# A change to a kernel

A Trainium2 kernel in Tile for eight cores. Each change is traced through the code before it is run; then its result is given, and at the end why.

## The inputs

From the reference program:

~~~python
kernel_name = 'mk_decoder_postln_d1_seqx_r8_10f5de'
~~~

The reference program's inputs, by name, type and shape, before any split over the cores:

~~~text
x: bfloat16 [16, 128, 128]
ctx_1024: bfloat16 [16, 77, 128]
L0_attn_W1: bfloat16 [128, 128]
L0_attn_W2: bfloat16 [128, 128]
L0_attn_W3: bfloat16 [128, 128]
L0_attn_Wo: bfloat16 [128, 128]
L0_xattn_Wq: bfloat16 [128, 128]
L0_ffn_gate_w: bfloat16 [128, 8]
L0_ffn_w1s: bfloat16 [8, 128, 512]
L0_ffn_w2s: bfloat16 [8, 512, 128]
L0_ffn_w3s: bfloat16 [8, 128, 512]
~~~

## The kernel

This version passes the check below.

~~~python
import math
import numpy as np
import ml_dtypes
import concourse.bass as bass
import concourse.tile as tile
from concourse import mybir
from concourse.replica_groups import get_cc_xor_peer_info
BF = mybir.dt.bfloat16
F32 = mybir.dt.float32
HF = mybir.dt.float16
U32 = mybir.dt.uint32
ACTF = mybir.ActivationFunctionType
ALU = mybir.AluOpType
AX = mybir.AxisListType
POOL = mybir.EngineType.Pool
PE = mybir.EngineType.PE
ACT = mybir.EngineType.Activation
DVE = mybir.EngineType.DVE
NB = 2
S = 128
D = 128
LK = 77
NE = 8
EPS = 1e-5
C_PM, C_MK, C_BM, C_I16, C_IO = 0, 128, 206, 214, 230
C_N = 238
def input_shard_spec():
    cores = ("core_a", "core_b", "hbm")
    return {"x": (cores, None, None), "ctx_1024": (cores, None, None)}
def _consts():
    t = np.zeros((128, C_N), np.float32)
    for c in range(8):
        for r in range(16):
            t[8 * r + c, C_PM + 16 * c + r] = 1.0
        t[16 * c:16 * c + 16, C_BM + c] = 1.0
    for p in range(128):
        t[p, C_I16 + p % 16] = 1.0
    t[:, C_IO:C_IO + 8] = np.arange(8)
    q = np.arange(128)[:, None]
    k = np.arange(LK)[None, :]
    t[:, C_MK:C_MK + LK] = np.where(k <= q, 0.0, -1e30)
    rope = np.zeros((128, 256), np.float32)
    inv = 1.0 / 10000.0 ** (np.arange(0, 16, 2, dtype=np.float32) / 16)
    pos = np.arange(128, dtype=np.float32)
    fr = np.repeat(pos[:, None] * inv[None, :], 2, axis=-1)
    cos, sin = np.cos(fr), np.sin(fr)
    order = np.array([8 * r + c for c in range(8) for r in range(16)])
    cosT, sinT = cos[order].T, sin[order].T
    for g in range(2):
        for blk in range(4):
            rows = slice(64 * g + 16 * blk, 64 * g + 16 * blk + 16)
            rope[rows, 0:128] = cosT if blk < 2 else sinT
            rope[rows, 128:256] = cosT if blk % 2 == 0 else sinT
    return t, rope
def kernel(tc: tile.TileContext, ins: dict, outs: list) -> None:
    nc = tc.nc
    out = outs[0]
    tab, rope = _consts()
    cdram = nc.inline_tensor(tab.astype(ml_dtypes.bfloat16), name="ktab")
    rdram = nc.inline_tensor(rope.astype(np.float16), name="krope")
    recv = nc.dram_tensor("recv", [NB, 8, 128, D], BF)
    import contextlib
    with contextlib.ExitStack() as st:
        sb = st.enter_context(tc.sbuf_pool(name="sb", bufs=1))
        wk = st.enter_context(tc.sbuf_pool(name="wk", bufs=3))
        pp = st.enter_context(tc.tile_pool(name="ps", bufs=1, space=bass.MemoryType.PSUM))
        tiles = _loads(tc, nc, ins, sb, cdram, rdram, recv)
        cc = st.enter_context(tc.collective(replica_groups=[list(range(8))], shared_outs=[recv[:]], sems=NB))
        with tc.manual_schedule(engines={PE, ACT, DVE, POOL}):
            mine = _compute(tc, nc, ins, sb, wk, pp, tiles)
        for b in range(NB):
            nc.scalar.dma_start(out=out[b], in_=mine[:, b])
        ndma = 4
        for arm in tc.SwitchCoreId(engines=[POOL], n=128):
            rank = arm.logical % 8
            if rank == 0:
                cc.wait_entry_barrier(synchronizes=[recv[:]])
                for b in range(NB):
                    cc.wait_inc(cc.sems[b], 7 * ndma, acquire=[recv[b]])
            else:
                peer = get_cc_xor_peer_info(arm.logical, rank)
                bits = [i for i in range(16) if peer.peer_dma_mask >> i & 1]
                k = (rank * ndma) % len(bits)
                use = (bits + bits)[k:k + ndma]
                mask = sum(1 << i for i in use)
                for b in range(NB):
                    cc.remote_dma(recv[b, rank], mine[:, b], remote_sem=cc.sems[b],
                                  pid=peer.peer_pid, routing_id=peer.peer_routing_id, dma_engine_mask=mask)
        orr = out.rearrange("(r b) (q s) h -> b r q (s h)", b=NB, q=16)
        for b in range(NB):
            nc.sync.dma_start(out=orr[b][1:8], in_=recv[b, 1:8].rearrange("r (q s) h -> r q (s h)", q=16))
def _loads(tc, nc, ins, sb, cdram, rdram, recv):
    def T(name, shape, dt):
        return sb.tile(shape, dt, name=name)
    xs = T("xs", [128, NB, D], BF)
    ct = T("ct", [128, C_N], BF)
    rt = T("rt", [128, 256], HF)
    w1, w2, w3, wo, wq = (T(n, [128, 128], BF) for n in ("w1", "w2", "w3", "wo", "wq"))
    cx = T("cx", [LK, NB, D], BF)
    gw = T("gw", [128, NE], BF)
    fw1 = T("fw1", [128, NE, 512], BF)
    fw3 = T("fw3", [128, NE, 512], BF)
    fw2 = T("fw2", [128, NE, 4, 128], BF)
    ident = T("ident", [128, 128], BF)
    R = T("R", [128, 8, 2, 16], BF)
    nm = [T(f"nm{b}", [128, 2, 64], BF) for b in range(NB)]
    vaug = [T(f"vaug{b}", [128, 8, 32], HF) for b in range(NB)]
    epst = T("epst", [128, 1], F32)
    half = T("half", [128, 1], F32)
    nc.sync.dma_start(out=w1[:], in_=ins["L0_attn_W1"][:, :])
    nc.scalar.dma_start(out=w2[:], in_=ins["L0_attn_W2"][:, :])
    nc.sync.dma_start(out=xs[:], in_=ins["x"].rearrange("b s e -> s b e"))
    nc.scalar.preload_act_table_set("natural_log_exp_and_others")
    nc.scalar.dma_start(out=w3[:], in_=ins["L0_attn_W3"][:, :])
    nc.sync.dma_start(out=rt[:], in_=rdram[:])
    nc.scalar.dma_start(out=ct[:], in_=cdram[:])
    nc.sync.dma_start(out=cx[:], in_=ins["ctx_1024"].rearrange("b s e -> s b e"))
    zero = T("zero", [128, 256], BF)
    nc.vector.memset(zero[:], 0.0)
    for b in range(NB):
        nc.sync.dma_start(out=recv[b, 1:8].rearrange("r (q s) h -> (r q) (s h)", q=64)[:, 0:256].rearrange("(j p) f -> p j f", p=64),
                          in_=zero[0:64].unsqueeze(1).to_broadcast([64, 7, 256]))
    return xs, ct, rt, w1, w2, w3, wo, wq, cx, gw, fw1, fw3, fw2, ident, R, nm, vaug, epst, half
def _compute(tc, nc, ins, sb, wk, pp, tiles):
    mm = nc.tensor.matmul
    V, A, G_ = nc.vector, nc.scalar, nc.gpsimd
    def ps(name, shape, bank, dt=F32):
        return pp.tile(shape, dt, name=name, offset=bank * 2048)
    def T(name, shape, dt):
        return sb.tile(shape, dt, name=name)
    (xs, ct, rt, w1, w2, w3, wo, wq, cx, gw, fw1, fw3, fw2, ident, R, nm, vaug, epst, half) = tiles
    w1r = ins["L0_ffn_w1s"].rearrange("e h i -> h e i")
    w3r = ins["L0_ffn_w3s"].rearrange("e h i -> h e i")
    w2r = ins["L0_ffn_w2s"].rearrange("e (p j) h -> p e j h", j=4)
    G_.memset(ident[:], 0.0)
    G_.affine_select(out=ident[:], in_=ident[:], compare_op=ALU.not_equal, fill=1.0, base=0,
                     pattern=[[-1, 128]], channel_multiplier=1)
    G_.dma_start(out=wq[:], in_=ins["L0_xattn_Wq"][:, :])
    G_.dma_start(out=wo[:], in_=ins["L0_attn_Wo"][:, :])
    G_.dma_start(out=gw[:], in_=ins["L0_ffn_gate_w"][:, :])
    for lo in (0, 4):
        nc.sync.dma_start(out=fw1[:, lo:lo + 4], in_=w1r[:, lo:lo + 4])
        nc.sync.dma_start(out=fw3[:, lo:lo + 4], in_=w3r[:, lo:lo + 4])
        nc.sync.dma_start(out=fw2[:, lo:lo + 4], in_=w2r[:, lo:lo + 4])
    V.memset(epst[:], EPS)
    V.memset(half[:], -0.5)
    for b in range(NB):
        V.memset(nm[b][:], 0.0)
        V.memset(vaug[b][:], 1.0)
    idv = ident[:].rearrange("p (c d two) -> p c d two", c=8, two=2)
    R1 = R[:, :, 1].rearrange("p c (d two) -> p c d two", two=2)
    V.tensor_copy(R[:, :, 0], ident[:].rearrange("p (c d) -> p c d", c=8))
    V.tensor_scalar(R1[:, :, :, 0], idv[:, :, :, 1], -1.0, None, ALU.mult)
    V.tensor_copy(R1[:, :, :, 1], idv[:, :, :, 0])
    wcq_p = ps("wcq_p", [128, 8, 2, 2, 16], 7)
    wck_p = ps("wck_p", [128, 8, 2, 32], 0)
    for t in range(2):
        mm(wcq_p[:, :, t], lhsT=w1[:], rhs=R[:, :, t].unsqueeze(2).to_broadcast([128, 8, 2, 16]),
           start=True, stop=True)
    mm(wck_p[:], lhsT=w2[:], rhs=R[:].rearrange("p c t d -> p c (t d)").unsqueeze(2).to_broadcast([128, 8, 2, 32]),
       start=True, stop=True)
    xT_p = ps("xT_p", [128, 4, 128], 6)
    for b in range(NB):
        mm(xT_p[:, b], lhsT=xs[:, b], rhs=ident[:], start=True, stop=True)
    mm(xT_p[:, 2], lhsT=w3[:], rhs=ident[:], start=True, stop=True)
    wc = T("wc", [128, 2, 8, 64], BF)
    xT = T("xT", [128, NB, 128], BF)
    w3T = T("w3T", [128, 128], BF)
    A.copy(wc[:, 0].rearrange("p c m -> p (c m)"), wcq_p[:].rearrange("p c t u d -> p (c t u d)"))
    V.tensor_copy(wc[:, 1].rearrange("p c m -> p (c m)"), wck_p[:].rearrange("p c u m -> p (c u m)"))
    A.copy(xT[:], xT_p[:, 0:2])
    A.copy(w3T[:], xT_p[:, 2])
    qk = [ps(f"qk{b}", [128, 2, 4, 8, 16], 2 + 2 * b) for b in range(NB)]
    def proj(b, w):
        for c in range(8):
            for g in range(2):
                mm(qk[b][64 * g:64 * g + 64, w, :, c, :], lhsT=wc[:, w, c], rhs=xT[:, b, 64 * g:64 * g + 64],
                   start=(c == 0), stop=(c == 7), skip_group_check=True)
    for w in range(2):
        proj(0, w)
    vt_p = ps("vt_p", [128, 512], 7)
    mm(vt_p[:, 0:256], lhsT=w3T[:], rhs=xT[:].rearrange("p b s -> p (b s)"), start=True, stop=True)
    for w in range(2):
        proj(1, w)
    wst = T("wst", [128, 6], F32)
    wmv = T("wmv", [128, 2], F32)
    wqc = T("wqc", [128, 128], HF)
    V.bn_stats(wst[:], wq[:])
    V.bn_aggr(wmv[:], wst[:])
    V.tensor_scalar(wqc[:], wq[:], wmv[:, 0:1], None, ALU.subtract)
    prep = ps("prep", [128, 3, 128], 6)
    mm(prep[:, 0], lhsT=wo[:], rhs=ident[:], start=True, stop=True)
    mm(prep[:, 1], lhsT=wq[:], rhs=ident[:], start=True, stop=True)
    mm(prep[:, 2], lhsT=wq[:], rhs=wqc[:], start=True, stop=True)
    ctx_p = vt_p[:, 256:256 + NB * LK].rearrange("p (b k) -> p b k", b=NB)
    for b in range(NB):
        mm(ctx_p[:, b], lhsT=cx[:, b], rhs=ident[0:LK, 0:LK], start=True, stop=True)
    tq = rt[:, 0:128].unsqueeze(1).to_broadcast([128, 4, 128])
    tk = rt[:, 128:256].unsqueeze(1).to_broadcast([128, 4, 128])
    qs = [T(f"q{b}", [128, 4, 128], HF) for b in range(NB)]
    ks = [T(f"k{b}", [128, 4, 128], HF) for b in range(NB)]
    raw = [[T(f"raw{b}{w}", [128, 4, 128], HF) for w in range(2)] for b in range(NB)]
    flat = lambda b, w: qk[b][:, w].rearrange("p i c r -> p i (c r)")
    vt = T("vt", [128, NB, 8, 16], HF)
    V.tensor_tensor(qs[0][:], flat(0, 0), tq, ALU.mult)
    A.copy(raw[0][1][:], flat(0, 1))
    V.tensor_tensor(ks[0][:], raw[0][1][:], tk, ALU.mult)
    A.copy(vt[:].rearrange("p b h r -> p (b h r)"), vt_p[:, 0:256])
    for w in range(2):
        A.copy(raw[1][w][:], flat(1, w))
    vexp = [T(f"vexp{b}", [128, 8, 8, 16], HF) for b in range(NB)]
    for b in range(NB):
        G_.tensor_tensor(
            vexp[b][:], vt[:, b].unsqueeze(2).to_broadcast([128, 8, 8, 16]),
            ct[:, C_BM:C_BM + 8].unsqueeze(1).unsqueeze(3).to_broadcast([128, 8, 8, 16]), ALU.mult)
    s_p = [ps(f"s{b}", [128, 2, 4, 128], 2 * b) for b in range(NB)]
    def scores(b):
        for i in range(4):
            for g in range(2):
                sl = slice(64 * g, 64 * g + 64)
                mm(s_p[b][:, g, i], lhsT=qs[b][sl, i], rhs=ks[b][sl, i], start=True, stop=True)
    def rmax(b, g):
        V.tensor_reduce(nm[b][:, g, 0:4], s_p[b][:, g], axis=AX.X, op=ALU.max, negate=True)
    wT = T("wT", [128, 2, 128], BF)
    Gs = T("Gs", [128, 128], HF)
    ctxT = T("ctxT", [128, NB, LK], BF)
    GC = T("GC", [128, NB, LK], HF)
    vx = T("vx", [LK, NB, D], HF)
    wop = T("wop", [128, 128], BF)
    A.copy(ctxT[:], ctx_p)
    A.copy(wT[:], prep[:, 0:2])
    A.mul(Gs[:], prep[:, 2], 1.0 / math.sqrt(D))
    scores(0)
    V.tensor_tensor(qs[1][:], raw[1][0][:], tq, ALU.mult)
    rmax(0, 0)
    V.tensor_tensor(ks[1][:], raw[1][1][:], tk, ALU.mult)
    rmax(0, 1)
    t_p = [ps(f"t{b}", [128, 2, 4, 128], 4 if b == 0 else 0) for b in range(NB)]
    pb = [None, None]
    nt = [T(f"nt{b}", [128, 128], BF) for b in range(NB)]
    E = [T(f"e{b}", [128, 2, 4, 128], HF) for b in range(NB)]
    def scoresT(b):
        for i in range(4):
            for g in range(2):
                sl = slice(64 * g, 64 * g + 64)
                mm(t_p[b][:, g, i], lhsT=ks[b][sl, i], rhs=qs[b][sl, i], start=(i == 0), stop=False,
                   skip_group_check=True)
    def nmT(b, g):
        sl = slice(64 * g, 64 * g + 64)
        mm(pb[b][sl, 0:128], lhsT=nm[b][:, g], rhs=ident[:], start=True, stop=True)
        A.copy(nt[b][sl], pb[b][sl, 0:128])
    def addmax(b, g):
        sl = slice(64 * g, 64 * g + 64)
        for i in range(4):
            sel = ident[sl, 64 * g + i:64 * g + i + 1].to_broadcast([64, 128])
            mm(t_p[b][:, g, i], lhsT=sel, rhs=nt[b][sl, :], start=False, stop=True, skip_group_check=True)
        A.activation(E[b][:, g], t_p[b][:, g], ACTF.Exp, scale=1.0 / math.sqrt(8.0))
    def vmm(b):
        for h in range(8):
            mm(pb[b][:, 128 + 16 * h:144 + 16 * h], lhsT=vexp[b][:, h].rearrange("p c r -> p (c r)"),
               rhs=ct[:, C_I16:C_I16 + 16], start=True, stop=True)
        A.copy(vaug[b][:, :, 0:16], pb[b][:, 128:256].rearrange("p (h d) -> p h d", h=8))
    pb[0] = ps("pb0", [128, 512], 6)
    scores(1)
    scoresT(0)
    nmT(0, 0)
    gc_p = vt_p[:, 0:NB * LK].rearrange("p (b k) -> p b k", b=NB)
    mm(gc_p, lhsT=Gs[:], rhs=ctxT[:], start=True, stop=True)
    mm(vt_p[:, 256:384], lhsT=ct[:, C_PM:C_PM + 128], rhs=wT[:, 0], start=True, stop=True)
    addmax(0, 0)
    A.copy(GC[:], gc_p)
    A.copy(wop[:], vt_p[:, 256:384])
    nmT(0, 1)
    rmax(1, 0)
    rmax(1, 1)
    addmax(0, 1)
    vmm(0)
    for b in range(NB):
        mm(vt_p[0:LK, 128 * b:128 * b + 128], lhsT=ctxT[:, b], rhs=wT[:, 1], start=True, stop=True)
    A.copy(vx[:], vt_p[0:LK, 0:256].rearrange("p (b d) -> p b d", b=NB))
    pb[1] = ps("pb1", [128, 512], 7)
    scoresT(1)
    for g in range(2):
        nmT(1, g)
    pa = [ps(f"pa{b}", [128, 512], 2 + b) for b in range(NB)]
    x2b = [T(f"x2b{b}", [128, 128], HF) for b in range(NB)]
    x2T = T("x2T", [128, NB, 128], HF)
    comb = [T(f"cm{b}", [128, NE], F32) for b in range(NB)]
    def chain(b):
        o_p = pb[b][:, 256:512].rearrange("p (h d) -> p h d", h=8)
        tl = lambda n, shape, dt: T(f"{n}{b}", shape, dt)
        z, zT_p = pa[b][:, 0:128], pa[b][:, 128:256]
        sc = pb[b][:, 0:LK]
        for h in range(8):
            mm(o_p[:, h, 0:17], lhsT=E[b][:, h // 4, h % 4], rhs=vaug[b][:, h, 0:17], start=True, stop=True)
        mm(z, lhsT=ident[:], rhs=xs[:, b], start=True, stop=False, skip_group_check=True)
        mm(zT_p, lhsT=xs[:, b], rhs=ident[:], start=False, stop=False, skip_group_check=True)
        mm(sc, lhsT=ident[:], rhs=ct[:, C_MK:C_MK + LK], start=True, stop=False)
        yield
        ri = tl("ri", [128, 8], F32)
        o2 = tl("o2", [128, 128], HF)
        V.reciprocal(ri[:], o_p[:, :, 16])
        V.tensor_tensor(o2[:].rearrange("p (h d) -> p h d", h=8), o_p[:, :, 0:16],
                        ri[:].unsqueeze(2).to_broadcast([128, 8, 16]), ALU.mult)
        yield
        zT = tl("zT", [128, 128], HF)
        mm(zT_p, lhsT=o2[:], rhs=wop[:], start=False, stop=True, skip_group_check=True)
        mm(z, lhsT=wop[:], rhs=o2[:], start=False, stop=True, skip_group_check=True)
        A.copy(zT[:], zT_p)
        s6, mv, lg, rs = (tl("sa", [128, 6], F32), tl("ma", [128, 2], F32), tl("la", [128, 1], F32),
                          tl("ra", [128, 1], F32))
        V.bn_stats(s6[:], z)
        V.bn_aggr(mv[:], s6[:])
        yield
        mm(sc, lhsT=zT[:], rhs=GC[:, b], start=False, stop=True)
        A.activation(lg[:], mv[:, 1:2], ACTF.Ln, bias=epst[:, 0:1])
        A.activation(rs[:], lg[:], ACTF.Exp, scale=-0.5)
        yield
        mx = tl("mx", [128, 1], F32)
        nx = tl("nx", [128, 1], F32)
        V.tensor_reduce(mx[:], sc, axis=AX.X, op=ALU.max, negate=True)
        V.tensor_tensor(nx[:], mx[:], rs[:], ALU.mult)
        yield
        pr = tl("pr", [128, LK], HF)
        sumx = tl("sumx", [128, 1], F32)
        A.activation(pr[:], sc, ACTF.Exp, bias=nx[:, 0:1], scale=rs[:, 0:1], accum_out=sumx[:, 0:1])
        x1 = tl("x1", [128, 128], F32)
        V.tensor_scalar(x1[:], z, mv[:, 0:1], rs[:, 0:1], ALU.subtract, ALU.mult)
        yield
        rx = tl("rx", [128, 1], F32)
        pt_p = pb[b][0:LK, 128:256]
        pT = tl("pT", [LK, 128], HF)
        mm(pt_p, lhsT=pr[:], rhs=ident[:], start=True, stop=True)
        V.reciprocal(rx[:], sumx[:])
        A.copy(pT[:], pt_p)
        yield
        pv = pa[b][:, 256:384]
        t2 = tl("t2", [128, 128], F32)
        mm(pv, lhsT=pT[:], rhs=vx[:, b], start=True, stop=True)
        V.scalar_tensor_tensor(t2[:], pv, rx[:, 0:1], x1[:], ALU.mult, ALU.add)
        yield
        s6, mv, lg, rs = (tl("sb", [128, 6], F32), tl("mb", [128, 2], F32), tl("lb", [128, 1], F32),
                          tl("rb", [128, 1], F32))
        V.bn_stats(s6[:], t2[:])
        V.bn_aggr(mv[:], s6[:])
        yield
        A.activation(lg[:], mv[:, 1:2], ACTF.Ln, bias=epst[:, 0:1])
        A.activation(rs[:], lg[:], ACTF.Exp, scale=-0.5)
        yield
        V.tensor_scalar(x2b[b][:], t2[:], mv[:, 0:1], rs[:, 0:1], ALU.subtract, ALU.mult)
        yield
        x2_p = pb[b][:, 256:384]
        mm(x2_p, lhsT=x2b[b][:], rhs=ident[:], start=True, stop=True)
        yield
        if b == NB - 1:
            A.preload_act_table_set("silu_and_others")
        A.copy(x2T[:, b], x2_p)
        yield
    c0, c1 = chain(0), chain(1)
    next(c0)
    next(c0)
    addmax(1, 0)
    next(c0)
    addmax(1, 1)
    vmm(1)
    next(c1)
    done = object()
    live = [c0, c1]
    while live:
        for c in list(live):
            if next(c, done) is done:
                live.remove(c)
    def router(b):
        lg_p = pb[b][:, 384:392]
        mm(lg_p, lhsT=x2T[:, b], rhs=gw[:], start=True, stop=True)
        tl = lambda n, shape, dt=F32: T(f"{n}{b}", shape, dt)
        lg, m8, i8, i8f = tl("lgt", [128, NE]), tl("m8", [128, 8]), tl("i8", [128, 8], U32), tl("i8f", [128, 8])
        dd, th, p1, ca, cb = tl("dd", [128, 1]), tl("th", [128, 1]), tl("p1", [128, 2]), tl("ca", [128, NE]), tl("cb", [128, NE])
        io8 = tl("io8", [128, NE])
        G_.tensor_copy(io8[:], ct[:, C_IO:C_IO + 8])
        V.tensor_copy(lg[:], lg_p)
        V.max(m8[:], lg[:])
        V.max_index(i8[:], m8[:], lg[:])
        G_.tensor_tensor(dd[:], m8[:, 0:1], m8[:, 1:2], ALU.subtract)
        A.activation(th[:], dd[:], ACTF.Tanh, scale=0.5)
        G_.tensor_copy(i8f[:], i8[:])
        G_.tensor_scalar(p1[:, 0:1], th[:], 0.5, 0.5, ALU.mult, ALU.add)
        G_.tensor_scalar(p1[:, 1:2], th[:], -0.5, 0.5, ALU.mult, ALU.add)
        G_.tensor_scalar(ca[:], io8[:], i8f[:, 0:1], p1[:, 0:1], ALU.is_equal, ALU.mult)
        G_.tensor_scalar(cb[:], io8[:], i8f[:, 1:2], p1[:, 1:2], ALU.is_equal, ALU.mult)
        G_.tensor_tensor(comb[b][:], ca[:], cb[:], ALU.add)
    mine = T("mine", [128, NB, D], BF)
    acc = [x2b[b][:] for b in range(NB)]
    units = ([(0, (0,)), (1, (0,)), (0, (1,)), (1, (1,))] + [(e, (0, 1)) for e in range(2, 6)]
             + [(6, (0,)), (7, (0,)), (6, (1,)), (7, (1,))])
    n = 0
    def first(e, bs):
        nonlocal n
        nb = len(bs)
        rhs = x2T[:, bs[0]:bs[0] + nb].rearrange("p b s -> p (b s)")
        per = 4 // nb
        its = []
        for c0 in range(0, 4, per):
            h1 = ps(f"h1_{n}", [128, per, 128 * nb], n % 2)
            h3 = ps(f"h3_{n}", [128, per, 128 * nb], 4 + n % 2)
            n += 1
            for j in range(per):
                mm(h1[:, j], lhsT=fw1[:, e, c0 + j::4], rhs=rhs, start=True, stop=True)
            for j in range(per):
                mm(h3[:, j], lhsT=fw3[:, e, c0 + j::4], rhs=rhs, start=True, stop=True)
            sl = wk.tile([128, per, 128 * nb], BF, name="sl")
            it = wk.tile([128, per, 128 * nb], BF, name="it")
            A.activation(sl[:], h1[:], ACTF.Silu)
            V.tensor_tensor(it[:], h3[:], sl[:], ALU.mult)
            its.append(it)
            yield its, per
    def second(e, bs, its, per, y_p, part):
        nb = len(bs)
        for k in range(nb):
            for j in range(per):
                mm(y_p[:, k], lhsT=its[part][:, j, 128 * k:128 * k + 128], rhs=fw2[:, e, part * per + j],
                   start=(part == 0 and k == 0 and j == 0), stop=(part == 4 // per - 1 and j == per - 1),
                   skip_group_check=True)
    def evac(u, e, bs, y_p):
        tail = e == 7 or (e == 6 and bs == (1,))
        if tail:
            for k, b in enumerate(bs):
                a = wk.tile([128, 128], F32, name=f"acc{b}")
                V.scalar_tensor_tensor(a[:], y_p[:, k], comb[b][:, e:e + 1], acc[b], ALU.mult, ALU.add)
                acc[b] = a[:]
            return
        for k, b in enumerate(bs):
            ysc = wk.tile([128, 128], F32, name=f"ysc{b}")
            a = wk.tile([128, 128], F32, name=f"acc{b}")
            A.activation(ysc[:], y_p[:, k], ACTF.Identity, scale=comb[b][:, e:e + 1])
            G_.tensor_tensor(a[:], acc[b], ysc[:], ALU.add)
            acc[b] = a[:]
    def ln3_stats(b):
        s6, mv, ve, rs = (T(f"sc{b}", [128, 6], F32), T(f"mc{b}", [128, 2], F32), T(f"vc{b}", [128, 1], F32),
                          T(f"rc{b}", [128, 1], F32))
        V.bn_stats(s6[:], acc[b])
        V.bn_aggr(mv[:], s6[:])
        if b == 0:
            G_.tensor_scalar(ve[:], mv[:, 1:2], EPS, 1.0, ALU.add, ALU.mult)
            G_.tensor_tensor(rs[:], ve[:], half[:], ALU.pow)
        else:
            A.activation(ve[:], mv[:, 1:2], ACTF.Ln, bias=epst[:, 0:1])
            A.activation(rs[:], ve[:], ACTF.Exp, scale=-0.5)
        return mv, rs
    def ln3_norm(b, mv, rs):
        V.tensor_scalar(mine[:, b], acc[b], mv[:, 0:1], rs[:, 0:1], ALU.subtract, ALU.mult)
    router(0)
    pend = []
    stats0 = None
    for u, (e, bs) in enumerate(units):
        y_p = ps(f"y{u}", [128, len(bs), 128], 2 + u % 2)
        part = 0
        for its, per in first(e, bs):
            pend.append((u, e, bs, list(its), per, y_p, part))
            part += 1
            if len(pend) > 1:
                u_, e_, bs_, its_, per_, y_, part_ = pend.pop(0)
                second(e_, bs_, its_, per_, y_, part_)
                if part_ == 4 // per_ - 1:
                    evac(u_, e_, bs_, y_)
                    if (e_, bs_) == (7, (0,)):
                        stats0 = ln3_stats(0)
        if u == 1:
            router(1)
    A.preload_act_table_set("natural_log_exp_and_others")
    u_, e_, bs_, its_, per_, y_, part_ = pend.pop(0)
    ln3_norm(0, *stats0)
    second(e_, bs_, its_, per_, y_, part_)
    evac(u_, e_, bs_, y_)
    ln3_norm(1, *ln3_stats(1))
    return mine
~~~

## The check

Each version is built for the chip and then run in the instruction-level simulator with its race detector on. The run must end, and the outputs must be finite and agree with the reference within bounds. A version can fail by a data race, a semaphore race, a deadlock, NaN or inf, wrong values, a read of memory that it has not written, or a refusal by the build. The simulator fills memory that was never written with NaN and refuses most reads of bytes that still belong to an earlier tile. Tile gives a tile its slot at its first write; tiles of one tag take their slots in the order in which the code first writes them, while other ready work may be reordered; a deadlock over slots is found when the kernel is built.

## Change 1, to the kernel above

~~~diff
--- before.py
+++ after.py
@@ -64,10 +64,8 @@
         sb = st.enter_context(tc.sbuf_pool(name="sb", bufs=1))
         wk = st.enter_context(tc.sbuf_pool(name="wk", bufs=3))
         pp = st.enter_context(tc.tile_pool(name="ps", bufs=1, space=bass.MemoryType.PSUM))
-        tiles = _loads(tc, nc, ins, sb, cdram, rdram, recv)
-        cc = st.enter_context(tc.collective(replica_groups=[list(range(8))], shared_outs=[recv[:]], sems=NB))
         with tc.manual_schedule(engines={PE, ACT, DVE, POOL}):
-            mine = _compute(tc, nc, ins, sb, wk, pp, tiles)
+            cc, mine = _compute(tc, nc, st, ins, sb, wk, pp, cdram, rdram, recv)
         for b in range(NB):
             nc.scalar.dma_start(out=out[b], in_=mine[:, b])
         ndma = 4
@@ -89,7 +87,11 @@
         orr = out.rearrange("(r b) (q s) h -> b r q (s h)", b=NB, q=16)
         for b in range(NB):
             nc.sync.dma_start(out=orr[b][1:8], in_=recv[b, 1:8].rearrange("r (q s) h -> r q (s h)", q=16))
-def _loads(tc, nc, ins, sb, cdram, rdram, recv):
+def _compute(tc, nc, st, ins, sb, wk, pp, cdram, rdram, recv):
+    mm = nc.tensor.matmul
+    V, A, G_ = nc.vector, nc.scalar, nc.gpsimd
+    def ps(name, shape, bank, dt=F32):
+        return pp.tile(shape, dt, name=name, offset=bank * 2048)
     def T(name, shape, dt):
         return sb.tile(shape, dt, name=name)
     xs = T("xs", [128, NB, D], BF)
@@ -102,213 +104,233 @@
     fw3 = T("fw3", [128, NE, 512], BF)
     fw2 = T("fw2", [128, NE, 4, 128], BF)
     ident = T("ident", [128, 128], BF)
+    cen = T("cen", [128, 128], BF)
     R = T("R", [128, 8, 2, 16], BF)
     nm = [T(f"nm{b}", [128, 2, 64], BF) for b in range(NB)]
     vaug = [T(f"vaug{b}", [128, 8, 32], HF) for b in range(NB)]
     epst = T("epst", [128, 1], F32)
     half = T("half", [128, 1], F32)
+    zero = T("zero", [64, 256], BF)
+    io8 = T("io8", [128, NE], F32)
+    V.memset(zero[:], 0.0)
+    G_.memset(ident[:], 0.0)
+    G_.affine_select(out=ident[:], in_=ident[:], compare_op=ALU.not_equal, fill=1.0, base=0,
+                     pattern=[[-1, 128]], channel_multiplier=1)
     nc.sync.dma_start(out=w1[:], in_=ins["L0_attn_W1"][:, :])
-    nc.scalar.dma_start(out=w2[:], in_=ins["L0_attn_W2"][:, :])
-    nc.sync.dma_start(out=xs[:], in_=ins["x"].rearrange("b s e -> s b e"))
-    nc.scalar.preload_act_table_set("natural_log_exp_and_others")
-    nc.scalar.dma_start(out=w3[:], in_=ins["L0_attn_W3"][:, :])
+    A.dma_start(out=xs[:], in_=ins["x"].rearrange("b s e -> s b e"))
+    nc.sync.dma_start(out=w2[:], in_=ins["L0_attn_W2"][:, :])
+    G_.dma_start(out=wq[:], in_=ins["L0_xattn_Wq"][:, :])
+    A.preload_act_table_set("natural_log_exp_and_others")
+    A.dma_start(out=w3[:], in_=ins["L0_attn_W3"][:, :])
+    G_.dma_start(out=wo[:], in_=ins["L0_attn_Wo"][:, :])
     nc.sync.dma_start(out=rt[:], in_=rdram[:])
-    nc.scalar.dma_start(out=ct[:], in_=cdram[:])
+    A.dma_start(out=ct[:], in_=cdram[:])
     nc.sync.dma_start(out=cx[:], in_=ins["ctx_1024"].rearrange("b s e -> s b e"))
-    zero = T("zero", [128, 256], BF)
-    nc.vector.memset(zero[:], 0.0)
-    for b in range(NB):
-        nc.sync.dma_start(out=recv[b, 1:8].rearrange("r (q s) h -> (r q) (s h)", q=64)[:, 0:256].rearrange("(j p) f -> p j f", p=64),
-                          in_=zero[0:64].unsqueeze(1).to_broadcast([64, 7, 256]))
-    return xs, ct, rt, w1, w2, w3, wo, wq, cx, gw, fw1, fw3, fw2, ident, R, nm, vaug, epst, half
-def _compute(tc, nc, ins, sb, wk, pp, tiles):
-    mm = nc.tensor.matmul
-    V, A, G_ = nc.vector, nc.scalar, nc.gpsimd
-    def ps(name, shape, bank, dt=F32):
-        return pp.tile(shape, dt, name=name, offset=bank * 2048)
-    def T(name, shape, dt):
-        return sb.tile(shape, dt, name=name)
-    (xs, ct, rt, w1, w2, w3, wo, wq, cx, gw, fw1, fw3, fw2, ident, R, nm, vaug, epst, half) = tiles
+    G_.dma_start(out=gw[:], in_=ins["L0_ffn_gate_w"][:, :])
     w1r = ins["L0_ffn_w1s"].rearrange("e h i -> h e i")
     w3r = ins["L0_ffn_w3s"].rearrange("e h i -> h e i")
     w2r = ins["L0_ffn_w2s"].rearrange("e (p j) h -> p e j h", j=4)
-    G_.memset(ident[:], 0.0)
-    G_.affine_select(out=ident[:], in_=ident[:], compare_op=ALU.not_equal, fill=1.0, base=0,
-                     pattern=[[-1, 128]], channel_multiplier=1)
-    G_.dma_start(out=wq[:], in_=ins["L0_xattn_Wq"][:, :])
-    G_.dma_start(out=wo[:], in_=ins["L0_attn_Wo"][:, :])
-    G_.dma_start(out=gw[:], in_=ins["L0_ffn_gate_w"][:, :])
     for lo in (0, 4):
         nc.sync.dma_start(out=fw1[:, lo:lo + 4], in_=w1r[:, lo:lo + 4])
         nc.sync.dma_start(out=fw3[:, lo:lo + 4], in_=w3r[:, lo:lo + 4])
         nc.sync.dma_start(out=fw2[:, lo:lo + 4], in_=w2r[:, lo:lo + 4])
+        if lo == 0:
+            for b in range(NB):
+                nc.sync.dma_start(
+                    out=recv[b, 1:8].rearrange("r (q s) h -> (r q) (s h)", q=64).rearrange("(j p) f -> p j f", p=64),
+                    in_=zero[:].unsqueeze(1).to_broadcast([64, 7, 256]))
     V.memset(epst[:], EPS)
     V.memset(half[:], -0.5)
     for b in range(NB):
         V.memset(nm[b][:], 0.0)
-        V.memset(vaug[b][:], 1.0)
     idv = ident[:].rearrange("p (c d two) -> p c d two", c=8, two=2)
     R1 = R[:, :, 1].rearrange("p c (d two) -> p c d two", two=2)
     V.tensor_copy(R[:, :, 0], ident[:].rearrange("p (c d) -> p c d", c=8))
     V.tensor_scalar(R1[:, :, :, 0], idv[:, :, :, 1], -1.0, None, ALU.mult)
     V.tensor_copy(R1[:, :, :, 1], idv[:, :, :, 0])
+    V.tensor_scalar(cen[:], ident[:], -1.0 / D, None, ALU.add)
+    for b in range(NB):
+        V.memset(vaug[b][:], 1.0)
     wcq_p = ps("wcq_p", [128, 8, 2, 2, 16], 7)
-    wck_p = ps("wck_p", [128, 8, 2, 32], 0)
+    xT_p = [ps("xT_p0", [128, 128], 6), ps("xT_p1", [128, 128], 5)]
+    wck_p = [ps("wck_p0", [128, 4, 2, 32], 0), ps("wck_p1", [128, 4, 2, 32], 4)]
+    wc = T("wc", [128, 2, 8, 64], BF)
+    xT = T("xT", [128, NB, 128], BF)
+    w3T = T("w3T", [128, 128], BF)
     for t in range(2):
         mm(wcq_p[:, :, t], lhsT=w1[:], rhs=R[:, :, t].unsqueeze(2).to_broadcast([128, 8, 2, 16]),
            start=True, stop=True)
-    mm(wck_p[:], lhsT=w2[:], rhs=R[:].rearrange("p c t d -> p c (t d)").unsqueeze(2).to_broadcast([128, 8, 2, 32]),
-       start=True, stop=True)
-    xT_p = ps("xT_p", [128, 4, 128], 6)
-    for b in range(NB):
-        mm(xT_p[:, b], lhsT=xs[:, b], rhs=ident[:], start=True, stop=True)
-    mm(xT_p[:, 2], lhsT=w3[:], rhs=ident[:], start=True, stop=True)
-    wc = T("wc", [128, 2, 8, 64], BF)
-    xT = T("xT", [128, NB, 128], BF)
-    w3T = T("w3T", [128, 128], BF)
     A.copy(wc[:, 0].rearrange("p c m -> p (c m)"), wcq_p[:].rearrange("p c t u d -> p (c t u d)"))
-    V.tensor_copy(wc[:, 1].rearrange("p c m -> p (c m)"), wck_p[:].rearrange("p c u m -> p (c u m)"))
-    A.copy(xT[:], xT_p[:, 0:2])
-    A.copy(w3T[:], xT_p[:, 2])
-    qk = [ps(f"qk{b}", [128, 2, 4, 8, 16], 2 + 2 * b) for b in range(NB)]
+    for b in range(NB):
+        mm(xT_p[b][:], lhsT=xs[:, b], rhs=ident[:], start=True, stop=True)
+    V.tensor_copy(xT[:, 0], xT_p[0][:])
+    A.copy(xT[:, 1], xT_p[1][:])
+    for t in range(2):
+        mm(wck_p[t][:], lhsT=w2[:], rhs=R[:, 4 * t:4 * t + 4].rearrange("p c t d -> p c (t d)").unsqueeze(2)
+           .to_broadcast([128, 4, 2, 32]), start=True, stop=True)
+    wst = T("wst", [128, 6], F32)
+    wmv = T("wmv", [128, 2], F32)
+    wqc = T("wqc", [128, 128], HF)
+    V.tensor_copy(wc[:, 1, 0:4].rearrange("p c m -> p (c m)"), wck_p[0][:].rearrange("p c u m -> p (c u m)"))
+    A.copy(wc[:, 1, 4:8].rearrange("p c m -> p (c m)"), wck_p[1][:].rearrange("p c u m -> p (c u m)"))
+    qk = [[ps(f"qk{b}{w}", [128, 4, 8, 16], 2 + 2 * b + w) for w in range(2)] for b in range(NB)]
     def proj(b, w):
         for c in range(8):
             for g in range(2):
-                mm(qk[b][64 * g:64 * g + 64, w, :, c, :], lhsT=wc[:, w, c], rhs=xT[:, b, 64 * g:64 * g + 64],
+                mm(qk[b][w][64 * g:64 * g + 64, :, c, :], lhsT=wc[:, w, c], rhs=xT[:, b, 64 * g:64 * g + 64],
                    start=(c == 0), stop=(c == 7), skip_group_check=True)
-    for w in range(2):
-        proj(0, w)
-    vt_p = ps("vt_p", [128, 512], 7)
-    mm(vt_p[:, 0:256], lhsT=w3T[:], rhs=xT[:].rearrange("p b s -> p (b s)"), start=True, stop=True)
-    for w in range(2):
-        proj(1, w)
-    wst = T("wst", [128, 6], F32)
-    wmv = T("wmv", [128, 2], F32)
-    wqc = T("wqc", [128, 128], HF)
+    tq = rt[:, 0:128].unsqueeze(1).to_broadcast([128, 4, 128])
+    tk = rt[:, 128:256].unsqueeze(1).to_broadcast([128, 4, 128])
+    qs = [T(f"q{b}", [128, 4, 128], HF) for b in range(NB)]
+    ks = [T(f"k{b}", [128, 4, 128], HF) for b in range(NB)]
+    raw = [T(f"raw{w}", [128, 4, 128], HF) for w in range(2)]
+    flat = lambda b, w: qk[b][w][:].rearrange("p i c r -> p i (c r)")
+    proj(0, 0)
+    V.tensor_tensor(qs[0][:], flat(0, 0), tq, ALU.mult)
+    w3_p = ps("w3_p", [128, 128], 1)
+    mm(w3_p[:], lhsT=w3[:], rhs=ident[:], start=True, stop=True)
+    A.copy(w3T[:], w3_p[:])
+    proj(0, 1)
+    V.tensor_tensor(ks[0][:], flat(0, 1), tk, ALU.mult)
     V.bn_stats(wst[:], wq[:])
     V.bn_aggr(wmv[:], wst[:])
     V.tensor_scalar(wqc[:], wq[:], wmv[:, 0:1], None, ALU.subtract)
     prep = ps("prep", [128, 3, 128], 6)
-    mm(prep[:, 0], lhsT=wo[:], rhs=ident[:], start=True, stop=True)
-    mm(prep[:, 1], lhsT=wq[:], rhs=ident[:], start=True, stop=True)
-    mm(prep[:, 2], lhsT=wq[:], rhs=wqc[:], start=True, stop=True)
-    ctx_p = vt_p[:, 256:256 + NB * LK].rearrange("p (b k) -> p b k", b=NB)
-    for b in range(NB):
-        mm(ctx_p[:, b], lhsT=cx[:, b], rhs=ident[0:LK, 0:LK], start=True, stop=True)
-    tq = rt[:, 0:128].unsqueeze(1).to_broadcast([128, 4, 128])
-    tk = rt[:, 128:256].unsqueeze(1).to_broadcast([128, 4, 128])
-    qs = [T(f"q{b}", [128, 4, 128], HF) for b in range(NB)]
-    ks = [T(f"k{b}", [128, 4, 128], HF) for b in range(NB)]
-    raw = [[T(f"raw{b}{w}", [128, 4, 128], HF) for w in range(2)] for b in range(NB)]
-    flat = lambda b, w: qk[b][:, w].rearrange("p i c r -> p i (c r)")
+    mm(prep[:, 0], lhsT=wq[:], rhs=cen[:], start=True, stop=True)
+    mm(prep[:, 1], lhsT=wo[:], rhs=ident[:], start=True, stop=True)
+    vt_p = ps("vt_p", [128, 256], 7)
+    mm(vt_p[:], lhsT=w3T[:], rhs=xT[:].rearrange("p b s -> p (b s)"), start=True, stop=True)
     vt = T("vt", [128, NB, 8, 16], HF)
-    V.tensor_tensor(qs[0][:], flat(0, 0), tq, ALU.mult)
-    A.copy(raw[0][1][:], flat(0, 1))
-    V.tensor_tensor(ks[0][:], raw[0][1][:], tk, ALU.mult)
-    A.copy(vt[:].rearrange("p b h r -> p (b h r)"), vt_p[:, 0:256])
-    for w in range(2):
-        A.copy(raw[1][w][:], flat(1, w))
+    A.copy(vt[:].rearrange("p b h r -> p (b h r)"), vt_p[:])
     vexp = [T(f"vexp{b}", [128, 8, 8, 16], HF) for b in range(NB)]
     for b in range(NB):
         G_.tensor_tensor(
             vexp[b][:], vt[:, b].unsqueeze(2).to_broadcast([128, 8, 8, 16]),
             ct[:, C_BM:C_BM + 8].unsqueeze(1).unsqueeze(3).to_broadcast([128, 8, 8, 16]), ALU.mult)
-    s_p = [ps(f"s{b}", [128, 2, 4, 128], 2 * b) for b in range(NB)]
+    for w in range(2):
+        proj(1, w)
+        A.copy(raw[w][:], flat(1, w))
+    mm(prep[:, 2], lhsT=wq[:], rhs=wqc[:], start=True, stop=True)
+    wT = T("wT", [128, 2, 128], BF)
+    Gs = T("Gs", [128, 128], HF)
+    A.copy(wT[:], prep[:, 0:2])
+    A.mul(Gs[:], prep[:, 2], 1.0 / math.sqrt(D))
+    s_p = [[ps(f"s{b}{g}", [128, 4, 128], 2 * b + g) for g in range(2)] for b in range(NB)]
+    t_p = [[ps(f"t{b}{g}", [128, 4, 128], (4 if b == 0 else 0) + g) for g in range(2)] for b in range(NB)]
+    nt = [T(f"nt{b}", [128, 128], BF) for b in range(NB)]
+    E = [T(f"e{b}", [128, 2, 4, 128], HF) for b in range(NB)]
     def scores(b):
         for i in range(4):
             for g in range(2):
                 sl = slice(64 * g, 64 * g + 64)
-                mm(s_p[b][:, g, i], lhsT=qs[b][sl, i], rhs=ks[b][sl, i], start=True, stop=True)
+                mm(s_p[b][g][:, i], lhsT=qs[b][sl, i], rhs=ks[b][sl, i], start=True, stop=True)
+    def scoresT(b):
+        for i in range(4):
+            for g in range(2):
+                sl = slice(64 * g, 64 * g + 64)
+                mm(t_p[b][g][:, i], lhsT=ks[b][sl, i], rhs=qs[b][sl, i], start=(i == 0), stop=False,
+                   skip_group_check=True)
     def rmax(b, g):
-        V.tensor_reduce(nm[b][:, g, 0:4], s_p[b][:, g], axis=AX.X, op=ALU.max, negate=True)
-    wT = T("wT", [128, 2, 128], BF)
-    Gs = T("Gs", [128, 128], HF)
+        V.tensor_reduce(nm[b][:, g, 0:4], s_p[b][g][:], axis=AX.X, op=ALU.max, negate=True)
+    def nmT(b, g):
+        sl = slice(64 * g, 64 * g + 64)
+        n_p = ps(f"n{b}{g}", [128, 128], 7)
+        mm(n_p[sl], lhsT=nm[b][:, g], rhs=ident[:], start=True, stop=True)
+        A.copy(nt[b][sl], n_p[sl])
+    def addmax(b, g):
+        sl = slice(64 * g, 64 * g + 64)
+        for i in range(4):
+            sel = ident[sl, 64 * g + i:64 * g + i + 1].to_broadcast([64, 128])
+            mm(t_p[b][g][:, i], lhsT=sel, rhs=nt[b][sl, :], start=False, stop=True, skip_group_check=True)
+    def expo(b, g):
+        A.activation(E[b][:, g], t_p[b][g][:], ACTF.Exp, scale=1.0 / math.sqrt(8.0))
+    def vmm(b):
+        v_p = ps(f"v_p{b}", [128, 8, 16], 7)
+        for h in range(8):
+            mm(v_p[:, h], lhsT=vexp[b][:, h].rearrange("p c r -> p (c r)"),
+               rhs=ct[:, C_I16:C_I16 + 16], start=True, stop=True)
+        A.copy(vaug[b][:, :, 0:16], v_p[:])
     ctxT = T("ctxT", [128, NB, LK], BF)
     GC = T("GC", [128, NB, LK], HF)
     vx = T("vx", [LK, NB, D], HF)
     wop = T("wop", [128, 128], BF)
-    A.copy(ctxT[:], ctx_p)
-    A.copy(wT[:], prep[:, 0:2])
-    A.mul(Gs[:], prep[:, 2], 1.0 / math.sqrt(D))
+    o_p = [None, None]
+    pa = [None, None]
+    pz = [None, None]
+    BA, BB, BC = (2, 7), (6, 3), (4, 5)
+    def av(b, g):
+        if g == 0:
+            o_p[b] = ps(f"o_p{b}", [128, 8, 32], BB[b])
+        for h in range(4 * g, 4 * g + 4):
+            mm(o_p[b][:, h, 0:17], lhsT=E[b][:, g, h % 4], rhs=vaug[b][:, h, 0:17], start=True, stop=True)
+    def resid(b):
+        pa[b] = ps(f"pa{b}", [128, 128], BA[b])
+        pz[b] = ps(f"pz{b}", [128, 128], BC[b])
+        mm(pz[b][:], lhsT=xs[:, b], rhs=ident[:], start=True, stop=False)
+        mm(pa[b][:], lhsT=ident[:], rhs=xs[:, b], start=True, stop=False)
     scores(0)
-    V.tensor_tensor(qs[1][:], raw[1][0][:], tq, ALU.mult)
+    V.tensor_tensor(qs[1][:], raw[0][:], tq, ALU.mult)
     rmax(0, 0)
-    V.tensor_tensor(ks[1][:], raw[1][1][:], tk, ALU.mult)
+    V.tensor_tensor(ks[1][:], raw[1][:], tk, ALU.mult)
     rmax(0, 1)
-    t_p = [ps(f"t{b}", [128, 2, 4, 128], 4 if b == 0 else 0) for b in range(NB)]
-    pb = [None, None]
-    nt = [T(f"nt{b}", [128, 128], BF) for b in range(NB)]
-    E = [T(f"e{b}", [128, 2, 4, 128], HF) for b in range(NB)]
-    def scoresT(b):
-        for i in range(4):
-            for g in range(2):
-                sl = slice(64 * g, 64 * g + 64)
-                mm(t_p[b][:, g, i], lhsT=ks[b][sl, i], rhs=qs[b][sl, i], start=(i == 0), stop=False,
-                   skip_group_check=True)
-    def nmT(b, g):
-        sl = slice(64 * g, 64 * g + 64)
-        mm(pb[b][sl, 0:128], lhsT=nm[b][:, g], rhs=ident[:], start=True, stop=True)
-        A.copy(nt[b][sl], pb[b][sl, 0:128])
-    def addmax(b, g):
-        sl = slice(64 * g, 64 * g + 64)
-        for i in range(4):
-            sel = ident[sl, 64 * g + i:64 * g + i + 1].to_broadcast([64, 128])
-            mm(t_p[b][:, g, i], lhsT=sel, rhs=nt[b][sl, :], start=False, stop=True, skip_group_check=True)
-        A.activation(E[b][:, g], t_p[b][:, g], ACTF.Exp, scale=1.0 / math.sqrt(8.0))
-    def vmm(b):
-        for h in range(8):
-            mm(pb[b][:, 128 + 16 * h:144 + 16 * h], lhsT=vexp[b][:, h].rearrange("p c r -> p (c r)"),
-               rhs=ct[:, C_I16:C_I16 + 16], start=True, stop=True)
-        A.copy(vaug[b][:, :, 0:16], pb[b][:, 128:256].rearrange("p (h d) -> p h d", h=8))
-    pb[0] = ps("pb0", [128, 512], 6)
+    ctx_p = ps("ctx_p", [128, NB, LK], 6)
+    for b in range(NB):
+        mm(ctx_p[:, b], lhsT=cx[:, b], rhs=ident[0:LK, 0:LK], start=True, stop=True)
+    A.copy(ctxT[:], ctx_p[:])
+    scoresT(0)
+    gc_p = ps("gc_p", [128, NB, LK], 6)
+    mm(gc_p[:], lhsT=Gs[:], rhs=ctxT[:], start=True, stop=True)
+    nmT(0, 0)
+    A.copy(GC[:], gc_p[:])
     scores(1)
-    scoresT(0)
-    nmT(0, 0)
-    gc_p = vt_p[:, 0:NB * LK].rearrange("p (b k) -> p b k", b=NB)
-    mm(gc_p, lhsT=Gs[:], rhs=ctxT[:], start=True, stop=True)
-    mm(vt_p[:, 256:384], lhsT=ct[:, C_PM:C_PM + 128], rhs=wT[:, 0], start=True, stop=True)
+    wop_p = ps("wop_p", [128, 128], 6)
+    mm(wop_p[:], lhsT=ct[:, C_PM:C_PM + 128], rhs=wT[:, 1], start=True, stop=True)
+    A.copy(wop[:], wop_p[:])
     addmax(0, 0)
-    A.copy(GC[:], gc_p)
-    A.copy(wop[:], vt_p[:, 256:384])
+    vx_p = ps("vx_p", [LK, NB, D], 6)
+    for b in range(NB):
+        mm(vx_p[:, b], lhsT=ctxT[:, b], rhs=wT[:, 0], start=True, stop=True)
     nmT(0, 1)
+    expo(0, 0)
     rmax(1, 0)
     rmax(1, 1)
+    scoresT(1)
     addmax(0, 1)
     vmm(0)
-    for b in range(NB):
-        mm(vt_p[0:LK, 128 * b:128 * b + 128], lhsT=ctxT[:, b], rhs=wT[:, 1], start=True, stop=True)
-    A.copy(vx[:], vt_p[0:LK, 0:256].rearrange("p (b d) -> p b d", b=NB))
-    pb[1] = ps("pb1", [128, 512], 7)
-    scoresT(1)
-    for g in range(2):
-        nmT(1, g)
-    pa = [ps(f"pa{b}", [128, 512], 2 + b) for b in range(NB)]
+    A.copy(vx[:], vx_p[:])
+    nmT(1, 0)
+    expo(0, 1)
+    av(0, 0)
+    addmax(1, 0)
+    nmT(1, 1)
+    expo(1, 0)
+    resid(0)
+    addmax(1, 1)
+    av(0, 1)
+    vmm(1)
+    av(1, 0)
+    resid(1)
+    G_.tensor_copy(io8[:], ct[:, C_IO:C_IO + 8])
+    cc = st.enter_context(tc.collective(replica_groups=[list(range(8))], shared_outs=[recv[:]], sems=NB))
     x2b = [T(f"x2b{b}", [128, 128], HF) for b in range(NB)]
     x2T = T("x2T", [128, NB, 128], HF)
     comb = [T(f"cm{b}", [128, NE], F32) for b in range(NB)]
     def chain(b):
-        o_p = pb[b][:, 256:512].rearrange("p (h d) -> p h d", h=8)
-        tl = lambda n, shape, dt: T(f"{n}{b}", shape, dt)
-        z, zT_p = pa[b][:, 0:128], pa[b][:, 128:256]
-        sc = pb[b][:, 0:LK]
-        for h in range(8):
-            mm(o_p[:, h, 0:17], lhsT=E[b][:, h // 4, h % 4], rhs=vaug[b][:, h, 0:17], start=True, stop=True)
-        mm(z, lhsT=ident[:], rhs=xs[:, b], start=True, stop=False, skip_group_check=True)
-        mm(zT_p, lhsT=xs[:, b], rhs=ident[:], start=False, stop=False, skip_group_check=True)
+        tl = lambda n, shape, dt=F32: T(f"{n}{b}", shape, dt)
+        z, zT_p = pa[b][:], pz[b][:]
+        ri, o2 = tl("ri", [128, 8]), tl("o2", [128, 128], HF)
+        V.reciprocal(ri[:], o_p[b][:, :, 16])
+        V.tensor_tensor(o2[:].rearrange("p (h d) -> p h d", h=8), o_p[b][:, :, 0:16],
+                        ri[:].unsqueeze(2).to_broadcast([128, 8, 16]), ALU.mult)
+        yield
+        sc_p = ps(f"sc{b}", [128, LK], BB[b])
+        sc = sc_p[:]
+        zT = tl("zT", [128, 128], HF)
+        mm(zT_p, lhsT=o2[:], rhs=wop[:], start=False, stop=True)
+        mm(z, lhsT=wop[:], rhs=o2[:], start=False, stop=True)
         mm(sc, lhsT=ident[:], rhs=ct[:, C_MK:C_MK + LK], start=True, stop=False)
-        yield
-        ri = tl("ri", [128, 8], F32)
-        o2 = tl("o2", [128, 128], HF)
-        V.reciprocal(ri[:], o_p[:, :, 16])
-        V.tensor_tensor(o2[:].rearrange("p (h d) -> p h d", h=8), o_p[:, :, 0:16],
-                        ri[:].unsqueeze(2).to_broadcast([128, 8, 16]), ALU.mult)
-        yield
-        zT = tl("zT", [128, 128], HF)
-        mm(zT_p, lhsT=o2[:], rhs=wop[:], start=False, stop=True, skip_group_check=True)
-        mm(z, lhsT=wop[:], rhs=o2[:], start=False, stop=True, skip_group_check=True)
         A.copy(zT[:], zT_p)
-        s6, mv, lg, rs = (tl("sa", [128, 6], F32), tl("ma", [128, 2], F32), tl("la", [128, 1], F32),
-                          tl("ra", [128, 1], F32))
+        s6, mv, lg, rs = tl("sa", [128, 6]), tl("ma", [128, 2]), tl("la", [128, 1]), tl("ra", [128, 1])
         V.bn_stats(s6[:], z)
         V.bn_aggr(mv[:], s6[:])
         yield
@@ -316,54 +338,44 @@
         A.activation(lg[:], mv[:, 1:2], ACTF.Ln, bias=epst[:, 0:1])
         A.activation(rs[:], lg[:], ACTF.Exp, scale=-0.5)
         yield
-        mx = tl("mx", [128, 1], F32)
-        nx = tl("nx", [128, 1], F32)
-        V.tensor_reduce(mx[:], sc, axis=AX.X, op=ALU.max, negate=True)
-        V.tensor_tensor(nx[:], mx[:], rs[:], ALU.mult)
-        yield
-        pr = tl("pr", [128, LK], HF)
-        sumx = tl("sumx", [128, 1], F32)
-        A.activation(pr[:], sc, ACTF.Exp, bias=nx[:, 0:1], scale=rs[:, 0:1], accum_out=sumx[:, 0:1])
-        x1 = tl("x1", [128, 128], F32)
+        mx, dif = tl("mx", [128, 1]), tl("dif", [128, LK])
+        V.tensor_reduce(mx[:], sc, axis=AX.X, op=ALU.max)
+        V.tensor_scalar(dif[:], sc, mx[:, 0:1], None, ALU.subtract)
+        yield
+        pr, sumx, x1 = tl("pr", [128, LK], HF), tl("sumx", [128, 1]), tl("x1", [128, 128])
+        A.activation(pr[:], dif[:], ACTF.Exp, scale=rs[:, 0:1], accum_out=sumx[:, 0:1])
         V.tensor_scalar(x1[:], z, mv[:, 0:1], rs[:, 0:1], ALU.subtract, ALU.mult)
         yield
-        rx = tl("rx", [128, 1], F32)
-        pt_p = pb[b][0:LK, 128:256]
-        pT = tl("pT", [LK, 128], HF)
-        mm(pt_p, lhsT=pr[:], rhs=ident[:], start=True, stop=True)
+        rx, pT = tl("rx", [128, 1]), tl("pT", [LK, 128], HF)
+        pt_p = ps(f"pt{b}", [LK, 128], BB[b])
+        mm(pt_p[:], lhsT=pr[:], rhs=ident[:], start=True, stop=True)
         V.reciprocal(rx[:], sumx[:])
-        A.copy(pT[:], pt_p)
-        yield
-        pv = pa[b][:, 256:384]
-        t2 = tl("t2", [128, 128], F32)
-        mm(pv, lhsT=pT[:], rhs=vx[:, b], start=True, stop=True)
-        V.scalar_tensor_tensor(t2[:], pv, rx[:, 0:1], x1[:], ALU.mult, ALU.add)
-        yield
-        s6, mv, lg, rs = (tl("sb", [128, 6], F32), tl("mb", [128, 2], F32), tl("lb", [128, 1], F32),
-                          tl("rb", [128, 1], F32))
-        V.bn_stats(s6[:], t2[:])
-        V.bn_aggr(mv[:], s6[:])
-        yield
-        A.activation(lg[:], mv[:, 1:2], ACTF.Ln, bias=epst[:, 0:1])
+        A.copy(pT[:], pt_p[:])
+        yield
+        pv = ps(f"pv{b}", [128, 128], BB[b])
+        t2, jk, ss = tl("t2", [128, 128]), tl("jk", [128, 128]), tl("ss", [128, 1])
+        mm(pv[:], lhsT=pT[:], rhs=vx[:, b], start=True, stop=True)
+        V.scalar_tensor_tensor(t2[:], pv[:], rx[:, 0:1], x1[:], ALU.mult, ALU.add)
+        V.scalar_tensor_tensor(jk[:], t2[:], 1.0, t2[:], ALU.mult, ALU.mult, accum_out=ss[:])
+        yield
+        lg, rs = tl("lb", [128, 1]), tl("rb", [128, 1])
+        A.activation(lg[:], ss[:], ACTF.Ln, bias=epst[:, 0:1], scale=1.0 / D)
         A.activation(rs[:], lg[:], ACTF.Exp, scale=-0.5)
-        yield
-        V.tensor_scalar(x2b[b][:], t2[:], mv[:, 0:1], rs[:, 0:1], ALU.subtract, ALU.mult)
-        yield
-        x2_p = pb[b][:, 256:384]
-        mm(x2_p, lhsT=x2b[b][:], rhs=ident[:], start=True, stop=True)
-        yield
         if b == NB - 1:
             A.preload_act_table_set("silu_and_others")
-        A.copy(x2T[:, b], x2_p)
+        yield
+        V.tensor_scalar(x2b[b][:], t2[:], rs[:, 0:1], None, ALU.mult)
+        yield
+        x2_p = ps(f"x2_p{b}", [128, 128], BB[b])
+        mm(x2_p[:], lhsT=x2b[b][:], rhs=ident[:], start=True, stop=True)
+        V.tensor_copy(x2T[:, b], x2_p[:])
         yield
     c0, c1 = chain(0), chain(1)
     next(c0)
+    expo(1, 1)
     next(c0)
-    addmax(1, 0)
+    av(1, 1)
     next(c0)
-    addmax(1, 1)
-    vmm(1)
-    next(c1)
     done = object()
     live = [c0, c1]
     while live:
@@ -371,14 +383,12 @@
             if next(c, done) is done:
                 live.remove(c)
     def router(b):
-        lg_p = pb[b][:, 384:392]
-        mm(lg_p, lhsT=x2T[:, b], rhs=gw[:], start=True, stop=True)
+        lg_p = ps(f"lg_p{b}", [128, NE], BB[b])
+        mm(lg_p[:], lhsT=x2T[:, b], rhs=gw[:], start=True, stop=True)
         tl = lambda n, shape, dt=F32: T(f"{n}{b}", shape, dt)
         lg, m8, i8, i8f = tl("lgt", [128, NE]), tl("m8", [128, 8]), tl("i8", [128, 8], U32), tl("i8f", [128, 8])
         dd, th, p1, ca, cb = tl("dd", [128, 1]), tl("th", [128, 1]), tl("p1", [128, 2]), tl("ca", [128, NE]), tl("cb", [128, NE])
-        io8 = tl("io8", [128, NE])
-        G_.tensor_copy(io8[:], ct[:, C_IO:C_IO + 8])
-        V.tensor_copy(lg[:], lg_p)
+        V.tensor_copy(lg[:], lg_p[:])
         V.max(m8[:], lg[:])
         V.max_index(i8[:], m8[:], lg[:])
         G_.tensor_tensor(dd[:], m8[:, 0:1], m8[:, 1:2], ALU.subtract)
@@ -453,7 +463,7 @@
     pend = []
     stats0 = None
     for u, (e, bs) in enumerate(units):
-        y_p = ps(f"y{u}", [128, len(bs), 128], 2 + u % 2)
+        y_p = ps(f"y{u}", [128, len(bs), 128], (2, 7)[u % 2])
         part = 0
         for its, per in first(e, bs):
             pend.append((u, e, bs, list(its), per, y_p, part))
@@ -473,4 +483,4 @@
     second(e_, bs_, its_, per_, y_, part_)
     evac(u_, e_, bs_, y_)
     ln3_norm(1, *ln3_stats(1))
-    return mine
+    return cc, mine
~~~

### Trace

1. The diff by hunk.
 - Kernel body: `_loads` is gone; `_compute` takes `st` and returns `cc, mine`; `tc.collective` is entered inside `tc.manual_schedule`.
 - Loads: `zero` becomes [64, 256]; DMAs move among the sync, ACT and POOL queues; the `recv` zero-fill follows the first expert half; `cen` and one shared `io8` are added.
 - Front: `xT_p`, `wck_p`, `qk`, `s_p`, `t_p` become one-bank tiles; new `w3_p` in bank 1; `raw` only for batch 1; `wT` swaps its halves and centers Wq.
 - Attention: `pb` is replaced by small tiles in banks 6 and 7, and by `BA`, `BB`, `BC`; `expo`, `av`, `resid` are split out.
 - Chain: `dif` replaces the bias; a sum of squares replaces the second `bn_stats`; `x2T` is copied by DVE.
 - Router and experts: `lg_p` in `BB[b]`; `y` in banks 2 and 7.

2. Zero-fill shape. `recv[b, 1:8]` is [7, 128, 128]; with q=64, s=2, so it becomes [448, 256], then `(j p)` with j=7, p=64. The source is [64, 7, 256]. Every byte of 256 columns is covered, so dropping `[:, 0:256]` changes nothing. `V.memset(zero[:], 0.0)` precedes the DMA, and Tile derives the wait.

3. Does `recv` become open to peers before it is zeroed? The fills for both batches are written in the first trip of `for lo in (0, 4)`, and `tc.collective(... shared_outs=[recv[:]] ...)` comes after `resid(1)`. The fill is therefore an earlier access of the declared buffer, as it was before. The remote writes and `cc.wait_entry_barrier` are still after `_compute`. `st` lives past the manual block, so `cc` stays open for the switch. The printed lines give no reordering; how the builder places the entry signal inside a manual block is not printed.

4. Front banks. Bank 7 `wcq_p`, 6 and 5 `xT_p`, 0 and 4 `wck_p`, 1 `w3_p`. `qk[b][w]` takes 2+2b+w: 2, 3, 4, 5. `qk10` in bank 4 follows the ACT copy of `wck_p[1]`; `qk11` in bank 5 follows `A.copy(xT[:, 1], ...)`. `prep` in bank 6 follows the DVE copy of `xT_p[0]`. Each is 512 fp32 or less. Every old reader is earlier in the code, so no slot wait points forward.

5. Do the `qk` flags survive the split? First trip c=0 clears the bank on the quadrants of half g; c=3 and c=7 use start=False on new columns, whose bits are clear, so they overwrite. The two halves write different quadrants. The PSUM page of the Trainium skill states exactly this clear-per-bank-and-quadrant rule. Right values.

6. Row tiles. In `scores` and `scoresT`, g=0 uses partitions 0-63 and g=1 uses 64-127. `s_p[b][g]` is bank 2b+g, `t_p[0][g]` 4+g, `t_p[1][g]` g. The two row tiles therefore never share a bank. `addmax(b, g)` uses the same row half as the `scoresT` matmuls in its bank. No collision there.

7. Attention banks in order. Bank 7: `vt_p`, `n00`, `n01`, `v_p0`, `n10`, `n11`, `v_p1`, `pa1`; each has its ACT copy written before the next first write. Bank 6: `prep`, `ctx_p`, `gc_p`, `wop_p`, `vx_p`, `o_p0`; `A.copy(vx[:], vx_p[:])` comes before `av(0, 0)`. Bank 3: `qk01`, `s11`, `o_p1`, with `rmax(1, 1)` between. Bank 2: `s10`, then `pa0`. Banks 4 and 5: `pz0` after `expo(0, 0)`, `pz1` after `expo(0, 1)`. Banks 0 and 1: `t_p[1]` after `rmax(0, *)`.

8. Is any operand read before its producer? `av(0, 0)` needs `expo(0, 0)` and `vmm(0)`: both earlier. `av(0, 1)` follows `expo(0, 1)`. `av(1, 0)` follows `expo(1, 0)` and `vmm(1)`. `expo(1, 1)` is after `addmax(1, 1)`, and `av(1, 1)` after it. The first `next(c0)` reads all eight heads of `o_p0`; chain 1 starts only in the loop, after `av(1, 1)`. `o_p[b][:, :, 16]` is written through `0:17` with the ones column of `vaug`. Nothing unwritten is read.

9. Chain in `BB[b]`: `sc`, `pt`, `pv`, `x2_p`, then `lg_p`. `sc` is first written after both DVE reads of `o_p`; its last read is `dif`, before `pt`; then `pT` copy, `t2`, and the `x2T` copy. `pa` and `pz` hold open groups alone in their banks from `resid` to stop=True, so no foreign start clears them. Closed.

10. Numbers of the centering. `cen` is 127/128 on the diagonal and -1/128 elsewhere, both exact in bf16. `prep[:, 0]` is Wq transposed minus the mean over its output index, so rows of `vx` have mean zero to rounding. `x1` has mean zero by its own normalization, hence `t2` too, and `ss/D` is the variance. `scale=1.0 / D` with `epst` matches. The swapped halves agree: `wop` uses `wT[:, 1]` (Wo), `vx` uses `wT[:, 0]`.

11. Does `accum_out=ss[:]` sum? The op pair is mult, mult, and the reduction operator is not written in the line; the Trainium skill does not say it for this instruction. The vector-engine notes describe an accumulator output as an extra read of the instruction's accumulator. A product instead of a sum would give wrong values; this remains the doubtful line. `ss` is fp32, and `t2` lies in SBUF, so operands are legal.

12. Softmax: `dif = sc - max`, then Exp with scale `rs`. Masked entries are near -1e30 times `rs`, giving 0; the diagonal is unmasked, so `sumx` is at least about 1. The silu preload follows chain 1's last Exp, and chain 0 is ahead by three steps; no later chain step uses Exp.

13. Experts: `h1` banks 0 and 1, `h3` 4 and 5, `y` 2 and 7, `lg_p` 6 and 3. `y0` follows the read of `pa0`, `y1` that of `pa1`; router(1) after u=1 meets only bank 3. `io8` is written by POOL from `ct` before both routers. SBUF growth is about 1.5 KiB, small.

14. Weighing: no certain fault was met. The riskiest new access is `accum_out` on the square, followed by the moved collective; the reuse of bank 7 by `pa1` is closed by the copy in `vmm(1)`. The forecast is that the version passes.

Verdict before the run: it passes the check (chance of passing: 83 in 100).

### Result

The version passed the check.

## Why change 1 passed

A near version read memory that it had not written, or went out of bounds:

~~~text
concourse.bass_interp.WorkerFailure: Worker process crashed during simulation: 1 (exit code 1), 2 (exit code 1), 3 (exit code 1), 4 (exit code 1), 5 (exit code 1), 6 (exit code 1), 7 (exit code 1), 8 (exit code 1)
Worker 1 raised RuntimeError: Attempt to read data for sbuf tensor zero_127 (id: 28) accessed memory that's uninitialized
(The other workers' errors are in this exception's `raised`, and on stderr.)
~~~

From that version to this one:

~~~diff
--- before.py
+++ after.py
@@ -113,4 +113,5 @@
     zero = T("zero", [64, 256], BF)
     io8 = T("io8", [128, NE], F32)
+    V.memset(zero[:], 0.0)
     G_.memset(ident[:], 0.0)
     G_.affine_select(out=ident[:], in_=ident[:], compare_op=ALU.not_equal, fill=1.0, base=0,
@@ -139,5 +140,4 @@
                     out=recv[b, 1:8].rearrange("r (q s) h -> (r q) (s h)", q=64).rearrange("(j p) f -> p j f", p=64),
                     in_=zero[:].unsqueeze(1).to_broadcast([64, 7, 256]))
-    V.memset(zero[:], 0.0)
     V.memset(epst[:], EPS)
     V.memset(half[:], -0.5)
~~~

The place that broke in the near version was the reshaped `zero` tile. It is now [64, 256] and is the source of the two `recv` fills, `in_=zero[:].unsqueeze(1).to_broadcast([64, 7, 256])`, issued inside `if lo == 0:`. In this version `V.memset(zero[:], 0.0)` stands right after the tile is made, ahead of those DMAs in the code. Tile tracks dependencies from the accesses already traced, so each fill gets a read-after-write wait on the memset.

The near version had the same memset after the loop that issues the fills, just before `V.memset(epst[:], EPS)`. There the fill is traced first, so no earlier writer exists to wait for; the memset becomes a later write that must follow the read. The message names the tile: "sbuf tensor zero_127 (id: 28) accessed memory that's uninitialized". It does not name the reading instruction; the fill is the only printed reader of `zero`. The two versions differ only in that line's place.

The deciding rule, a write must be traced before the read that depends on it, comes from the code order and Tile's access tracking; the simulator's refusal to read uninitialized memory exposes the breach.

The moved `tc.collective` also holds: it still comes after both fills in the code, and the sends remain after `_compute`.

On a chip. No chip run of this version is shown, and a pass in the simulator leaves that open.

The trace in hindsight. Step 2 decided it: it names the memset as preceding the fill, the very line whose place differs in the near version. Step 14 ranks `accum_out` and the collective as riskiest instead.

Step 13 is false in "SBUF growth is about 1.5 KiB". Per partition, `cen`, `jk`, `dif` and `ss` add about 1.9 KiB, but the two dropped `raw` tiles alone free 2 KiB, and one `io8`, `nx`, `sb` and `mb` go too, so the total shrinks by about a quarter KiB. Step 1 is loose in two places: only `xs` and `w2` change queue, between sync and ACT, while the POOL loads stay on POOL; and `xT_p` and `wck_p` already held one bank each before they were split.

Step 12's "chain 0 is ahead by three steps" stands: three `next(c0)` calls run first, the loop then advances both, and the lead of three holds until chain 0 ends. Its "diagonal is unmasked" holds only for q < 77; for q of 77 and above no key is masked, and `sumx` is still at least about 1 because `dif` reaches 0.

The pass settles step 11's doubt, the accumulator sums, and step 3's, left on unprinted builder behaviour.

To carry over. When loads and memsets are reordered in a Tile kernel, check for each DMA source that its writer stands earlier in the code than the DMA, since a writer traced later gives the read nothing to wait for.
